# A change to a kernel

A Trainium2 kernel in raw Bass. Each change is traced through the code before it is run; then its result is given, and at the end why.

## The reference

~~~python
import numpy as np
import jax
import jax.numpy as jnp
def _softmax(x, axis=-1):
    return jax.nn.softmax(x, axis=axis)
def _gelu(x):
    return jax.nn.gelu(x, approximate=True)
def _silu(x):
    return jax.nn.silu(x)
def _sigmoid(x):
    return jax.nn.sigmoid(x)
def _layernorm(x, axis=-1, eps=1e-05):
    m = jnp.mean(x, axis=axis, keepdims=True)
    v = jnp.var(x, axis=axis, keepdims=True)
    return (x - m) / jnp.sqrt(v + eps)
def _scatter_add(tgt, idx, src, axis=0):
    return tgt.at[idx].add(src)
def _segment_sum(src, seg, n):
    return jax.ops.segment_sum(src, seg, n)
kernel_name = 'mk_rec_standalone_d1_rec_r8_17ae1a'
def setup_inputs(seed: int=0):
    np.random.seed(seed)
    _w = jnp.asarray
    def _rec_inputs():
        import jax
        import jax.numpy as jnp
        _rk = jax.random.key(seed)
        r_x = -0.000104943 + 0.999951 * jax.random.normal(jax.random.fold_in(_rk, 1), (1024, 24, 1024), jnp.float32)
        return r_x
    r_x = _rec_inputs()
    def _L0_rec_setup():
        import jax, jax.numpy as jnp
        import numpy as np
        B = 1024
        T = 24
        S = 1024
        key = jax.random.key(seed)
        k1, k2, k3, k4, k5 = jax.random.split(key, 5)
        x = jax.random.normal(k1, (B, T, S), dtype=jnp.float32)
        W1 = jax.random.normal(k2, (S, T), dtype=jnp.float32) * (1.0 / np.sqrt(T))
        b1 = jax.random.normal(k3, (S,), dtype=jnp.float32) * 0.01
        W2 = jax.random.normal(k4, (S, S), dtype=jnp.float32) * (1.0 / np.sqrt(S))
        b2 = jax.random.normal(k5, (S,), dtype=jnp.float32) * 0.01
        return {'x': x, 'W1': W1, 'b1': b1, 'W2': W2, 'b2': b2}
    _L0_rec_all = _L0_rec_setup()
    _L0_rec_in = {k: v for k, v in _L0_rec_all.items() if k in ('W1', 'b1', 'W2', 'b2')}
    del _L0_rec_all
    return {'r_x': r_x, 'L0_rec_W1': _L0_rec_in['W1'], 'L0_rec_b1': _L0_rec_in['b1'], 'L0_rec_W2': _L0_rec_in['W2'], 'L0_rec_b2': _L0_rec_in['b2']}
def reference(r_x, L0_rec_W1, L0_rec_b1, L0_rec_W2, L0_rec_b2):
    import jax
    import jax.numpy as jnp
    def _L0_rec_ref(x, W1, b1, W2, b2):
        import jax, jax.numpy as jnp
        import numpy as np
        B = 1024
        T = 24
        S = 1024
        h = jax.nn.sigmoid(jnp.einsum('bts,st->bs', x, W1) + b1)
        return h @ W2.T + b2
    y = _L0_rec_ref(r_x, L0_rec_W1, L0_rec_b1, L0_rec_W2, L0_rec_b2)
    return y
_drawn_inputs = setup_inputs
def setup_inputs(seed=0):
    import zlib
    import numpy as np
    out = dict(_drawn_inputs(seed))
    spreads = {}
    factors = {'L0_rec_b1': 8.0, 'L0_rec_b2': 3.149}
    for name, (base, spread) in spreads.items():
        noise = np.random.default_rng([zlib.crc32(name.encode()), seed]).standard_normal(out[name].shape)
        drawn = base * np.exp(spread * noise) if base else spread * noise
        out[name] = jnp.asarray(drawn.astype(out[name].dtype))
    for name, factor in factors.items():
        out[name] = (out[name] * factor).astype(out[name].dtype)
    return out
~~~

## The kernel

This version passes the check below.

~~~python
from contextlib import ExitStack
import concourse.bass as bass
from concourse import mybir
F32 = mybir.dt.float32
F32R = mybir.dt.float32r
ALU = mybir.AluOpType
ACT = mybir.ActivationFunctionType
P = 128
BANK = 512
STAGES = (
    (0, 0, 4, 0, (2, 3, 5, 7, 9, 11, 13, 15, 17, 18), "keep"),
    (0, 4, 6, 0, (0, 2, 3, 5, 6, 8, 9, 11, 12, 14, 15, 17), "last"),
    (4, 0, 6, 6, (0, 2, 3, 5, 6, 8, 9, 11, 12, 14, 18, 20, 21, 23), "keep"),
    (4, 4, 6, 10, (1, 3, 4, 6, 7, 9, 11, 13), "last"),
)
CUT = 2
NC = 4
def rec_kernel(nc, x, W1, b1, W2, b2, out):
    B, T, S = x.shape
    O = W2.shape[0]
    JT = BANK // P
    SC = S // P
    OH = O // BANK
    NS = len(STAGES)
    LAST = NS - 1
    RING = 5
    NATS = 6
    XBANKS = 6
    REST = 12
    assert (B, T, S, O) == (2 * BANK, 24, 1024, 1024)
    pools = [s[2] for s in STAGES]
    splits = [s[3] for s in STAGES]
    fate = [s[5] for s in STAGES]
    NK0, NK = pools[0], max(pools)
    HALF = JT // 2
    halves = [[(0, CUT), (CUT, JT - CUT)] if r else [(0, JT)] for r in splits]
    loads = [[(t, 0, JT) for t in range(pools[i], T - splits[i])] for i in range(NS)]
    for i in range(NS):
        loads[i] += [(t, *half) for half in halves[i] for t in range(T - splits[i], T) if splits[i]]
    units = []
    for i in range(NS):
        order = []
        for t, row, n in loads[i]:
            if t == T - 2:
                order += [("n", 0, c, row, n) for c in range(NC)]
            order += [("x", t, c, row, n) for c in range(NC)]
        units.append(order)
    first_unit = [sum(len(o) for o in units[:i]) for i in range(NS)]
    UNITS = sum(len(o) for o in units)
    sums = [[(c, *half) for half in halves[i] for c in range(NC)] for i in range(NS)]
    sums[LAST] = [(c, 0, CUT) for c in range(NC)] + [(c, j, 1) for j in range(CUT, JT) for c in range(NC)]
    first_sum = [sum(len(o) for o in sums[:i]) for i in range(NS)]
    TAIL = NC
    OUTS = OH * JT
    kept_at = [OUTS * sum(f == "keep" for f in fate[:i]) for i in range(NS)]
    added_at = [OUTS * sum(f != "keep" for f in fate[:i]) for i in range(NS)]
    SUBS = JT // min(CUT, JT - CUT)
    held, use_end, signals = {}, [], {}
    for i in range(NS):
        for v, (t, row, n) in enumerate(loads[i]):
            if v and n < JT and loads[i][v - 1][2] == n and held[i, loads[i][v - 1][0], loads[i][v - 1][1]][1] + 2 <= JT // n:
                sub = held[i, loads[i][v - 1][0], loads[i][v - 1][1]][1] + 1
            else:
                use_end.append(0)
                sub = 0
            use = len(use_end) - 1
            signals[use % RING, sub] = signals.get((use % RING, sub), 0) + 16
            held[i, t, row] = (use, sub, signals[use % RING, sub])
            use_end[use] = first_unit[i] + units[i].index(("x", t, NC - 1, row, n))
    parts = [(i, k, f) for i in range(NS) for k in range(pools[i]) for f in range(2)]
    first_part = [2 * sum(pools[:i]) for i in range(NS)]
    def sum_turned(i, f):
        return first_unit[i] + max(v for v, u in enumerate(units[i])
                                   if u[0] == "n" and u[3] < (f + 1) * HALF and u[3] + u[4] > f * HALF) + 1
    def sums_made(m):
        return m + 1 - 2 * (parts[m][0] + 1)
    def sum_end(i, p):
        c, row, n = sums[i][p]
        return first_unit[i] + max(v for v, u in enumerate(units[i]) if u[2] == c and u[3] <= row < u[3] + u[4]) + 1
    def sum_of(i, c, j):
        return max(p for p, (sc, row, n) in enumerate(sums[i]) if sc == c and row <= j < row + n)
    def unit_before(i, v):
        c, row, n = units[i][v][2:]
        same = [w for w in range(v) if units[i][w][2] == c and units[i][w][3] < row + n and units[i][w][3] + units[i][w][4] > row]
        return same[-1] if same else None
    x_v = x.rearrange("(j p) t s -> p j t s", p=P)
    out_v = out.rearrange("(j p) o -> p j o", p=P)
    w2_v = W2.rearrange("(h j p) s -> h p j s", p=P, j=JT)
    with ExitStack() as ctx:
        def sb(name, shape, dt=F32):
            return ctx.enter_context(nc.sbuf_tensor(name, shape, dt))
        def sem(name):
            return ctx.enter_context(nc.semaphore(name))
        ring = sb("ring", [P, RING, JT, BANK])
        nat = sb("nat", [P, NATS, HALF, BANK])
        w_hi = sb("w_hi", [P, SC, O], F32R)
        w_lo = sb("w_lo", [P, SC, O], F32R)
        y = sb("y", [P, JT, O])
        acc = sb("acc", [P, NC, BANK])
        h = sb("h", [P, NC, BANK])
        h_hi = sb("h_hi", [P, NC, BANK], F32R)
        h_lo = sb("h_lo", [P, NC, BANK], F32R)
        w1all = sb("w1all", [P, NK, S])
        b2x = sb("b2x", [P, O], F32R)
        ones = sb("ones", [P, P], F32R)
        w1 = sb("w1", [P, SC * T])
        b1row = sb("b1row", [SC, P])
        b1col = sb("b1col", [P, SC])
        ident = sb("ident", [P, P])
        xbank = [ctx.enter_context(nc.psum_tensor(f"xbank{n}", [P, BANK], F32)) for n in range(XBANKS)]
        pbank = [ctx.enter_context(nc.psum_tensor(f"pbank{n}", [P, BANK], F32)) for n in range(2)]
        x_loaded = [[sem(f"x_loaded{n}_{k}") for k in range(SUBS)] for n in range(RING)]
        nat_loaded = [sem(f"nat_loaded{n}") for n in range(NATS)]
        w2_loaded = [sem(f"w2_loaded{n}") for n in range(OH)]
        w1_loaded = sem("w1_loaded")
        b1_loaded = sem("b1_loaded")
        b2_loaded = sem("b2_loaded")
        b2_zeroed = sem("b2_zeroed")
        b2_rounded = sem("b2_rounded")
        b2_ready = sem("b2_ready")
        ones_ready = sem("ones_ready")
        ident_zeroed = sem("ident_zeroed")
        ident_ready = sem("ident_ready")
        set_turned = sem("set_turned")
        set_kept = sem("set_kept")
        w2_turned = sem("w2_turned")
        w_hi_ready = sem("w_hi_ready")
        w_lo_ready = sem("w_lo_ready")
        unit_turned = sem("unit_turned")
        unit_added = sem("unit_added")
        nat_weighed = sem("nat_weighed")
        nat_added = sem("nat_added")
        h_ready = sem("h_ready")
        h_hi_ready = sem("h_hi_ready")
        h_lo_ready = sem("h_lo_ready")
        tail_hi = sem("tail_hi")
        tail_lo = sem("tail_lo")
        out_summed = sem("out_summed")
        part_kept = sem("part_kept")
        y_added = sem("y_added")
        group_stored = [sem(f"group_stored{n}") for n in range(2)]
        stored = sem("stored")
        block = ctx.enter_context(nc.Block())
        def out_half(n):
            j, oh = divmod(n, OH)
            return j, slice(oh * BANK, (oh + 1) * BANK)
        def steps_of(i):
            return 3 * NC + (fate[i] == "keep")
        def part_end(i):
            return first_unit[i] + max(v for v, u in enumerate(units[i]) if u[3] == 0) + 1
        AHEAD = 16
        LATE = 8
        HEAD = OH * CUT * steps_of(LAST)
        STRETCHES = (
            (OUTS * steps_of(0), first_unit[1] + 2 * NC, first_unit[1] + len(units[1]) * 4 // 5),
            (OUTS * steps_of(1), first_unit[2] + 2 * NC, part_end(2) + NC),
            (AHEAD, part_end(2) + 2 * NC, first_unit[3]),
            (OUTS * steps_of(2) - AHEAD - LATE, first_unit[3], part_end(3)),
            (LATE, part_end(3), part_end(3) + 2 * NC),
            (HEAD - REST, part_end(3) + 2 * NC, UNITS),
        )
        tiles_to = [0]
        for order in units:
            for unit in order:
                tiles_to.append(tiles_to[-1] + unit[4])
        def steps_due(u):
            due = 0
            for steps, a, b in STRETCHES:
                if u >= a:
                    due += -(-steps * (tiles_to[min(u + 1, b)] - tiles_to[a]) // (tiles_to[b] - tiles_to[a]))
            return due
        def steps_to(outs):
            return sum(steps_of(g // OUTS) for g in range(outs))
        def out_end(g):
            i, n = divmod(g, OUTS)
            if any(n == OH * row for row, _ in halves[i]):
                return steps_to(g + 1) + 2 * NC + (fate[i] == "keep")
            return steps_to(g + 1)
        def outs_due(u):
            return sum(out_end(g) <= steps_due(u) for g in range((NS - 1) * OUTS + OH * CUT))
        EARLY, SETN = 1 + NK0, 1 + 2 * NK
        SETS = {4 + q: q for q in range(EARLY)}
        SETS.update({38 + 2 * q: EARLY + q for q in range(SETN - EARLY)})
        ROWS = [(0, k) for k in range(NK0)] + [(1, k) for k in range(NK)] + [(0, k) for k in range(NK0, NK)]
        W2S = {14 + 3 * m if m < SC else 58 + 3 * (m - SC): m for m in range(OH * SC)}
        @block.sync
        def _(sp):
            sp.dma_start(w1[:, :].rearrange("p (c t) -> p c t", t=T),
                         W1.rearrange("(c p) t -> p c t", p=P)).then_inc(w1_loaded, 16)
            m = 0
            for i, (j0, c0, _, _, places, _) in enumerate(STAGES):
                for at, (t, row, n) in enumerate(loads[i]):
                    if at in places:
                        s, k, f = parts[m]
                        if m >= NATS and parts[m - NATS][1] < pools[parts[m - NATS][0]] - 1:
                            sp.wait_ge(nat_added, sums_made(m - NATS + 2))
                        elif m >= NATS:
                            sp.wait_ge(unit_turned, sum_turned(parts[m - NATS][0], parts[m - NATS][2]))
                        sj, sc = STAGES[s][0] + HALF * f, STAGES[s][1]
                        sp.dma_start(nat[:, m % NATS, :, :],
                                     x_v[:, sj:sj + HALF, k, sc * P:(sc + NC) * P]).then_inc(nat_loaded[m % NATS], 16)
                        m += 1
                    use, sub, _ = held[i, t, row]
                    if use >= RING and sub == 0:
                        sp.wait_ge(unit_turned, use_end[use - RING] + 1)
                    sp.dma_start(ring[:, use % RING, sub * n:(sub + 1) * n, :],
                                 x_v[:, j0 + row:j0 + row + n, t, c0 * P:(c0 + NC) * P]).then_inc(x_loaded[use % RING][sub], 16)
                    if i == 0 and at == 1:
                        sp.dma_start(y[:, :, :], w2_v[0]).then_inc(w2_loaded[0], 16)
                    if i == 0 and at == 13:
                        sp.wait_ge(w2_turned, SC)
                        sp.dma_start(y[:, :, :], w2_v[1]).then_inc(w2_loaded[1], 16)
            for n in range(OUTS):
                j, cols = out_half(n)
                sp.wait_ge(y_added, added_at[LAST] + n + 1)
                sp.dma_start(out_v[:, JT + j, cols], y[:, j, cols]).then_inc(stored, 16)
            sp.wait_ge(stored, 16 * OUTS)
            sp.wait_ge(group_stored[0], 32)
            sp.wait_ge(group_stored[1], 32)
        @block.tensor
        def _(pe):
            def turn_unit(i, v):
                u = first_unit[i] + v
                kind, t, c, row, n = units[i][v]
                if u >= XBANKS:
                    pe.wait_ge(unit_added, u + 1 - XBANKS)
                end = first_part[i] + 2 * pools[i]
                if kind == "x":
                    use, sub, value = held[i, t, row]
                    if c == 0:
                        pe.wait_ge(x_loaded[use % RING][sub], value)
                elif c == 0:
                    pe.wait_ge(nat_added, sums_made(end - 2 + (row + n - 1) // HALF))
                for a in range(n):
                    if kind == "x":
                        tile = ring[:, use % RING, sub * n + a, c * P:(c + 1) * P]
                    else:
                        tile = nat[:, (end - 2 + (row + a) // HALF) % NATS, (row + a) % HALF, c * P:(c + 1) * P]
                    mm = pe.transpose(xbank[u % XBANKS][:, a * P:(a + 1) * P], tile, ident[:, :])
                mm.then_inc(unit_turned, 1)
            def turn_set(q):
                if q == EARLY:
                    pe.wait_ge(w_lo_ready, SC)
                elif q >= 2:
                    pe.wait_ge(set_kept, q - 1)
                if q == 0:
                    pe.wait_ge(b1_loaded, 16)
                    pe.transpose(pbank[0][:, 0:SC], b1row[:, :], ident[0:SC, 0:SC]).then_inc(set_turned, 1)
                    return
                if q == 1:
                    pe.wait_ge(w1_loaded, 16)
                half, k = ROWS[q - 1]
                for a in range(4):
                    row = w1[:, bass.ds((half * 4 + a) * T + k, 1)].to_broadcast([P, P])
                    mm = pe.transpose(pbank[q % 2][:, a * P:(a + 1) * P], row, ident[:, :])
                mm.then_inc(set_turned, 1)
            def turn_w2(m):
                n, c = divmod(m, SC)
                if c == 0:
                    pe.wait_ge(w2_loaded[n], 16)
                    pe.wait_ge(set_kept, (EARLY, SETN)[n])
                if m >= 2:
                    pe.wait_ge(w_lo_ready, m - 1)
                for j in range(JT):
                    mm = pe.transpose(pbank[m % 2][:, j * P:(j + 1) * P], y[:, j, c * P:(c + 1) * P], ident[:, :])
                mm.then_inc(w2_turned, 1)
            def product_step(step):
                i = max(s for s in range(NS) if steps_to(OUTS * s) <= step)
                per, bias = steps_of(i), int(fate[i] == "keep")
                half = max(r for r, (row, _) in enumerate(halves[i]) if steps_to(OUTS * i) + OH * row * per <= step)
                row = halves[i][half][0]
                k = step - steps_to(OUTS * i) - OH * row * per
                high = 2 * NC + bias
                n, r = divmod(k, per)
                if k < 2 * high:
                    n, r = divmod(k, high)
                elif k < 2 * per:
                    n, r = (k - 2 * high) // NC, high + (k - 2 * high) % NC
                first = n == 0
                n += OH * row
                j, cols = out_half(n)
                if r == 0:
                    if i == 0 and n == 0:
                        pe.wait_ge(w_lo_ready, OH * SC)
                        pe.wait_ge(b2_ready, 1)
                        pe.wait_ge(ones_ready, 1)
                    back, at = divmod(OUTS * i + n - 2, OUTS)
                    if back >= 0 and fate[back] == "keep":
                        pe.wait_ge(part_kept, kept_at[back] + at + 1)
                    if back >= 0 and fate[back] != "keep":
                        pe.wait_ge(y_added, added_at[back] + at + 1)
                rows = slice(j * P, (j + 1) * P)
                if r < bias:
                    pe.matmul(pbank[n % 2][:, :], ones[:, :], b2x[:, cols], start=True, stop=False)
                    return
                if r < high:
                    c, a, w = (r - bias) // 2, h_hi, (w_hi, w_lo)[(r - bias) % 2]
                    if first:
                        pe.wait_ge(h_hi_ready, first_sum[i] + sum_of(i, c, j) + 1)
                else:
                    c, a, w = r - high, h_lo, w_hi
                    if first:
                        pe.wait_ge(h_lo_ready, first_sum[i] + sum_of(i, c, j) + 1)
                mm = pe.matmul(pbank[n % 2][:, :], a[:, c, rows], w[:, STAGES[i][1] + c, cols],
                               start=r == 0, stop=r == per - 1)
                if r == per - 1:
                    mm.then_inc(out_summed, 1)
            pe.wait_ge(ident_ready, 1)
            for i in range(NS):
                for v in range(len(units[i])):
                    turn_unit(i, v)
                    if i == 0 and v in SETS:
                        turn_set(SETS[v])
                    if i == 0 and v in W2S:
                        turn_w2(W2S[v])
                    for step in range(steps_due(first_unit[i] + v - 1), steps_due(first_unit[i] + v)):
                        product_step(step)
            for step in range(steps_due(UNITS - 1), steps_to(OUTS * LAST + OH * CUT)):
                product_step(step)
            for n in range(OH * CUT, OUTS):
                j, cols = out_half(n)
                bank = xbank[(UNITS + n - OH * CUT) % XBANKS]
                pe.wait_ge(unit_added, UNITS - XBANKS + n - OH * CUT + 1)
                for c in range(NC):
                    if n % OH == 0:
                        pe.wait_ge(tail_lo, sum_of(LAST, c, j) - TAIL + 1)
                    for k, (a, w) in enumerate(((h_hi, w_hi), (h_hi, w_lo), (h_lo, w_hi))):
                        mm = pe.matmul(bank[:, :], a[:, c, j * P:(j + 1) * P], w[:, STAGES[LAST][1] + c, cols],
                                       start=c == 0 and k == 0, stop=c == NC - 1 and k == 2)
                mm.then_inc(out_summed, 1)
        @block.vector
        def _(dve):
            def add_unit(i, v):
                u = first_unit[i] + v
                kind, t, c, row, n = units[i][v]
                bank, total = xbank[u % XBANKS][:, :n * P], acc[:, c, row * P:(row + n) * P]
                weight = w1[:, bass.ds((STAGES[i][1] + c) * T + t, 1)]
                dve.wait_ge(unit_turned, u + 1)
                before = unit_before(i, v)
                if before is None:
                    if i > 0:
                        dve.wait_ge(h_ready, first_sum[i - 1] + sum_of(i - 1, c, JT - 1) + 1)
                    nc.vector.tensor_scalar(total, bank, weight, None, ALU.mult).then_inc(unit_added, 1)
                    return
                dve.wait_ge(unit_added, first_unit[i] + before + 1)
                if kind == "n":
                    nc.vector.tensor_tensor(total, bank, total, ALU.add).then_inc(unit_added, 1)
                else:
                    nc.vector.scalar_tensor_tensor(out=total, in0=bank, scalar=weight, in1=total,
                                                   op0=ALU.mult, op1=ALU.add).then_inc(unit_added, 1)
            def split_w2(m):
                n, c = divmod(m, SC)
                cols = slice(n * BANK, (n + 1) * BANK)
                dve.wait_ge(w_hi_ready, m + 1)
                nc.vector.tensor_tensor(w_lo[:, c, cols], pbank[m % 2][:, :], w_hi[:, c, cols].bitcast(F32),
                                        ALU.subtract).then_inc(w_lo_ready, 1)
            def low_part(i, p):
                c, row, n = sums[i][p]
                rows = slice(row * P, (row + n) * P)
                dve.wait_ge(h_hi_ready, first_sum[i] + p + 1)
                nc.vector.tensor_tensor(h_lo[:, c, rows], h[:, c, rows], h_hi[:, c, rows].bitcast(F32),
                                        ALU.subtract).then_inc(h_lo_ready, 1)
            lows = {}
            for i in range(NS):
                if splits[i]:
                    lows.update({part_end(i) + NC + 2 * c: (i, c) for c in range(NC)})
                if i < LAST:
                    lows.update({first_unit[i + 1] + NC + 2 * c: (i, len(sums[i]) - NC + c) for c in range(NC)})
            def add_out(i, n, bank):
                j, cols = out_half(n)
                dve.wait_ge(out_summed, OUTS * i + n + 1)
                dve.wait_ge(part_kept, kept_at[i - 1] + n + 1)
                nc.vector.tensor_tensor(y[:, j, cols], bank[:, :], y[:, j, cols], ALU.add).then_inc(y_added, 1)
            dve.wait_ge(w1_loaded, 16)
            for i in range(NS):
                for v in range(len(units[i])):
                    u = first_unit[i] + v
                    add_unit(i, v)
                    if i == 0 and v - 2 in W2S:
                        split_w2(W2S[v - 2])
                    if u in lows:
                        low_part(*lows[u])
                    for g in range(outs_due(u - 2), outs_due(u - 1)):
                        if fate[g // OUTS] != "keep":
                            add_out(g // OUTS, g % OUTS, pbank[g % 2])
            for p in range(TAIL, len(sums[LAST])):
                c, j, _ = sums[LAST][p]
                rows = slice(j * P, (j + 1) * P)
                dve.wait_ge(h_ready, first_sum[LAST] + p + 1)
                nc.vector.tensor_copy(h_hi[:, c, rows], h[:, c, rows]).then_inc(tail_hi, 1)
                dve.wait_ge(tail_hi, p - TAIL + 1)
                nc.vector.tensor_tensor(h_lo[:, c, rows], h[:, c, rows], h_hi[:, c, rows].bitcast(F32),
                                        ALU.subtract).then_inc(tail_lo, 1)
            for g in range(outs_due(UNITS - 2), OUTS * LAST + OH * CUT):
                add_out(LAST, g - OUTS * LAST, pbank[g % 2])
            for n in range(OH * CUT, OUTS):
                add_out(LAST, n, xbank[(UNITS + n - OH * CUT) % XBANKS])
        @block.scalar
        def _(act):
            act.dma_start(b1row[:, :], b1.rearrange("(c p) -> c p", p=P)).then_inc(b1_loaded, 16)
            for p in (0, 32):
                act.dma_start(h[p:p + 1, 0:OH, :], b2.rearrange("(a h n) -> a h n", a=1, n=BANK)).then_inc(b2_loaded, 16)
            def keep_set(q):
                act.wait_ge(set_turned, q + 1)
                if q == 0:
                    nc.scalar.copy(b1col[:, :], pbank[0][:, 0:SC]).then_inc(set_kept, 1)
                    return
                half, k = ROWS[q - 1]
                nc.scalar.copy(w1all[:, k, half * BANK:(half + 1) * BANK], pbank[q % 2][:, :]).then_inc(set_kept, 1)
            def high_w2(m):
                n, c = divmod(m, SC)
                act.wait_ge(w2_turned, m + 1)
                nc.scalar.copy(w_hi[:, c, n * BANK:(n + 1) * BANK], pbank[m % 2][:, :]).then_inc(w_hi_ready, 1)
            act.wait_ge(b2_loaded, 32)
            act.wait_ge(b2_zeroed, 1)
            for p in (0, 32):
                nc.scalar.copy(b2x[p:p + 1, :].rearrange("a (h n) -> a h n", n=BANK),
                               h[p:p + 1, 0:OH, :]).then_inc(b2_rounded, 1)
            for q in range(EARLY):
                keep_set(q)
            for m in range(SC):
                high_w2(m)
            for q in range(EARLY, SETN):
                keep_set(q)
            for m in range(SC, OH * SC):
                high_w2(m)
            def keep_out(i, n):
                j, cols = out_half(n)
                if i == 2 and n == 0:
                    act.wait_ge(group_stored[0], 32)
                if i == 2 and n == OUTS // 2:
                    act.wait_ge(group_stored[1], 32)
                act.wait_ge(out_summed, OUTS * i + n + 1)
                nc.scalar.copy(y[:, j, cols], pbank[n % 2][:, :]).then_inc(part_kept, 1)
            def store_tile(j):
                act.wait_ge(y_added, OH * (j + 1))
                act.dma_start(out_v[:, j, :], y[:, j, :]).then_inc(group_stored[j // 2], 16)
            def sigmoid(i, p):
                c, row, n = sums[i][p]
                rows = slice(row * P, (row + n) * P)
                act.wait_ge(unit_added, sum_end(i, p))
                nc.scalar.activation(h[:, c, rows], acc[:, c, rows], ACT.Sigmoid,
                                     bias=b1col[:, bass.ds(STAGES[i][1] + c, 1)]).then_inc(h_ready, 1)
                if i < LAST or p < TAIL:
                    act.wait_ge(h_ready, first_sum[i] + p + 1)
                    nc.scalar.copy(h_hi[:, c, rows], h[:, c, rows]).then_inc(h_hi_ready, 1)
            act.wait_ge(set_kept, 1)
            act.wait_ge(b2_ready, 1)
            kept = 0
            for i in range(NS):
                for half, (row, n) in enumerate(halves[i]):
                    if i == 2 and half == 0:
                        store_tile(0)
                        store_tile(1)
                    if i == 3 and half == 0:
                        store_tile(2)
                        store_tile(3)
                    part = [p for p, s in enumerate(sums[i]) if row <= s[1] < row + n]
                    outs = outs_due(sum_end(i, part[0]) - 1)
                    for g in range(kept, outs):
                        if fate[g // OUTS] == "keep":
                            keep_out(g // OUTS, g % OUTS)
                    kept = outs
                    if i > 0:
                        act.wait_ge(h_lo_ready, min(first_sum[i], first_sum[LAST]))
                        act.wait_ge(out_summed, OUTS * (i - 1) + OH * (row + n))
                    for p in part:
                        sigmoid(i, p)
        @block.gpsimd
        def _(pool):
            nc.gpsimd.memset(ident[:, :], 0.0).then_inc(ident_zeroed, 1)
            pool.wait_ge(ident_zeroed, 1)
            nc.gpsimd.affine_select(out=ident[:, :], in_=ident[:, :], compare_op=ALU.not_equal, fill=1.0, base=0,
                                    pattern=[[-1, P]], channel_multiplier=1).then_inc(ident_ready, 1)
            nc.gpsimd.memset(b2x[:, :].bitcast(F32), 0.0).then_inc(b2_zeroed, 1)
            nc.gpsimd.memset(ones[:, :].bitcast(F32), 1.0).then_inc(ones_ready, 1)
            pool.wait_ge(ones_ready, 1)
            pool.wait_ge(b2_zeroed, 1)
            pool.wait_ge(b2_rounded, 2)
            low = b2x[32:33, :].rearrange("a (h n) -> a h n", n=BANK)
            nc.gpsimd.tensor_tensor(low, h[32:33, 0:OH, :], low.bitcast(F32), ALU.subtract).then_inc(b2_ready, 1)
            pool.wait_ge(b2_ready, 1)
            def weigh(m):
                i, k, f = parts[m]
                c0 = STAGES[i][1]
                row = w1all[:, k, c0 * P:(c0 + NC) * P].unsqueeze(1).to_broadcast([P, HALF, NC * P])
                slot = nat[:, m % NATS, :, :]
                pool.wait_ge(nat_loaded[m % NATS], 16 * (m // NATS + 1))
                if k == 0 and f == 0 and i < 3:
                    pool.wait_ge(set_kept, (EARLY, EARLY + NK, SETN)[i])
                nc.gpsimd.tensor_tensor(slot, slot, row, ALU.mult).then_inc(nat_weighed, 1)
            def add_sum(m):
                k = parts[m][1]
                slot = nat[:, m % NATS, :, :]
                pool.wait_ge(nat_weighed, m + 1)
                if k > 1:
                    pool.wait_ge(nat_added, sums_made(m - 2))
                nc.gpsimd.tensor_tensor(slot, slot, nat[:, (m - 2) % NATS, :, :], ALU.add).then_inc(nat_added, 1)
            for m, (_, k, _) in enumerate(parts):
                weigh(m)
                if k > 0:
                    add_sum(m)
_INS = ["r_x", "L0_rec_W1", "L0_rec_b1", "L0_rec_W2", "L0_rec_b2"]
def kernel(**inputs):
    import numpy as np
    import concourse.bacc as bacc
    from concourse.bass_utils import run_bass_kernel_spmd as run
    nc = bacc.Bacc("TRN2", target_bir_lowering=False, num_devices=1)
    arrays, args = {}, []
    for name in _INS:
        a = np.ascontiguousarray(inputs[name])
        arrays[f"in_{name}"] = a
        args.append(nc.dram_tensor(f"in_{name}", a.shape, mybir.dt.from_np(a.dtype), kind="ExternalInput").ap())
    rows, cols = inputs["r_x"].shape[0], inputs["L0_rec_W2"].shape[0]
    args.append(nc.dram_tensor("out_y", (rows, cols), F32, kind="ExternalOutput").ap())
    rec_kernel(nc, *args)
    r = run(nc, [arrays], core_ids=[0])
    return r.results[0]["out_y"]
~~~

## The check

Each version is built for the chip and then run in the instruction-level simulator with its race detector on. The run must end, and the outputs must be finite and agree with the reference within bounds. A version can fail by a data race, a semaphore race, a deadlock, NaN or inf, wrong values, a read of memory that it has not written, or a refusal by the build. The simulator fills memory that was never written with NaN and refuses most reads of bytes that still belong to an earlier tile. The race detector takes semaphore waits and drains, with what follows from them, as order. Queue order serves between TensorE's matmuls and transposes, except in the row-tile case below; on another engine it does not order a compute instruction's write after an earlier compute instruction's read, whatever the distance. It also counts as data races, when nothing orders them, two engines on one PSUM bank and 32-partition quadrant, reads included; two matmuls from different row tiles of one tiling mode into one bank and quadrant; and two Pool instructions in which different Q7 cores both read or both write the same 16 partitions, the cores being counted from each operand's start partition. A wait on an engine's compute instruction covers its earlier compute instructions. Most reads of SBUF or PSUM bytes last written under another tensor's name are refused, padding included.

## Change 1, to the kernel above

~~~diff
--- before.py
+++ after.py
@@ -8,12 +8,11 @@
 P = 128
 BANK = 512
 STAGES = (
-    (0, 0, 4, 0, (2, 3, 5, 7, 9, 11, 13, 15, 17, 18), "keep"),
-    (0, 4, 6, 0, (0, 2, 3, 5, 6, 8, 9, 11, 12, 14, 15, 17), "last"),
-    (4, 0, 6, 6, (0, 2, 3, 5, 6, 8, 9, 11, 12, 14, 18, 20, 21, 23), "keep"),
-    (4, 4, 6, 10, (1, 3, 4, 6, 7, 9, 11, 13), "last"),
+    (0, 0, 4, 0, (2, 3, 5, 7, 9, 11, 12, 13, 15, 16, 17, 18), "keep"),
+    (0, 4, 7, 0, (0, 1, 3, 4, 5, 7, 8, 9, 11, 12, 13, 14, 15, 16), "last"),
+    (4, 0, 7, 6, (0, 1, 3, 4, 5, 7, 8, 9, 10, 12, 14, 17, 19, 21), "keep"),
+    (4, 4, 7, 8, (0, 1, 2, 4, 5, 6, 8, 9, 11, 13), "last"),
 )
-CUT = 2
 NC = 4
 def rec_kernel(nc, x, W1, b1, W2, b2, out):
     B, T, S = x.shape
@@ -24,9 +23,10 @@
     NS = len(STAGES)
     LAST = NS - 1
     RING = 5
-    NATS = 6
-    XBANKS = 6
+    NATS = 7
+    XBANKS = 5
     REST = 12
+    CUT = JT // 2
     assert (B, T, S, O) == (2 * BANK, 24, 1024, 1024)
     pools = [s[2] for s in STAGES]
     splits = [s[3] for s in STAGES]
@@ -41,13 +41,19 @@
     for i in range(NS):
         order = []
         for t, row, n in loads[i]:
-            if t == T - 2:
+            order += [("x", t, c, row, n) for c in range(NC)]
+            if t == T - 1:
                 order += [("n", 0, c, row, n) for c in range(NC)]
-            order += [("x", t, c, row, n) for c in range(NC)]
         units.append(order)
     first_unit = [sum(len(o) for o in units[:i]) for i in range(NS)]
     UNITS = sum(len(o) for o in units)
-    sums = [[(c, *half) for half in halves[i] for c in range(NC)] for i in range(NS)]
+    PAIRS = [(0, CUT), (CUT, JT - CUT)]
+    sums = []
+    for i in range(NS):
+        if splits[i]:
+            sums.append([(c, *pair) for pair in PAIRS for c in range(NC)])
+        else:
+            sums.append([(c, *pair) for c in range(NC) for pair in PAIRS])
     sums[LAST] = [(c, 0, CUT) for c in range(NC)] + [(c, j, 1) for j in range(CUT, JT) for c in range(NC)]
     first_sum = [sum(len(o) for o in sums[:i]) for i in range(NS)]
     TAIL = NC
@@ -97,7 +103,6 @@
         w_lo = sb("w_lo", [P, SC, O], F32R)
         y = sb("y", [P, JT, O])
         acc = sb("acc", [P, NC, BANK])
-        h = sb("h", [P, NC, BANK])
         h_hi = sb("h_hi", [P, NC, BANK], F32R)
         h_lo = sb("h_lo", [P, NC, BANK], F32R)
         w1all = sb("w1all", [P, NK, S])
@@ -109,6 +114,7 @@
         ident = sb("ident", [P, P])
         xbank = [ctx.enter_context(nc.psum_tensor(f"xbank{n}", [P, BANK], F32)) for n in range(XBANKS)]
         pbank = [ctx.enter_context(nc.psum_tensor(f"pbank{n}", [P, BANK], F32)) for n in range(2)]
+        hbank = ctx.enter_context(nc.psum_tensor("hbank", [P, BANK], F32))
         x_loaded = [[sem(f"x_loaded{n}_{k}") for k in range(SUBS)] for n in range(RING)]
         nat_loaded = [sem(f"nat_loaded{n}") for n in range(NATS)]
         w2_loaded = [sem(f"w2_loaded{n}") for n in range(OH)]
@@ -146,6 +152,10 @@
             return j, slice(oh * BANK, (oh + 1) * BANK)
         def steps_of(i):
             return 3 * NC + (fate[i] == "keep")
+        def h_held(i, p):
+            n = sums[i][p][2]
+            at = (first_sum[i] + p) % 2 if n == CUT else (p - TAIL) % JT
+            return hbank[:, at * n * P:(at + 1) * n * P]
         def part_end(i):
             return first_unit[i] + max(v for v, u in enumerate(units[i]) if u[3] == 0) + 1
         AHEAD = 16
@@ -196,6 +206,8 @@
                             sp.wait_ge(nat_added, sums_made(m - NATS + 2))
                         elif m >= NATS:
                             sp.wait_ge(unit_turned, sum_turned(parts[m - NATS][0], parts[m - NATS][2]))
+                        if m == NATS - 1:
+                            sp.wait_ge(b2_ready, 1)
                         sj, sc = STAGES[s][0] + HALF * f, STAGES[s][1]
                         sp.dma_start(nat[:, m % NATS, :, :],
                                      x_v[:, sj:sj + HALF, k, sc * P:(sc + NC) * P]).then_inc(nat_loaded[m % NATS], 16)
@@ -276,7 +288,6 @@
                     n, r = divmod(k, high)
                 elif k < 2 * per:
                     n, r = (k - 2 * high) // NC, high + (k - 2 * high) % NC
-                first = n == 0
                 n += OH * row
                 j, cols = out_half(n)
                 if r == 0:
@@ -295,11 +306,11 @@
                     return
                 if r < high:
                     c, a, w = (r - bias) // 2, h_hi, (w_hi, w_lo)[(r - bias) % 2]
-                    if first:
+                    if n % (OH * CUT) == 0:
                         pe.wait_ge(h_hi_ready, first_sum[i] + sum_of(i, c, j) + 1)
                 else:
                     c, a, w = r - high, h_lo, w_hi
-                    if first:
+                    if n % (OH * CUT) == 0:
                         pe.wait_ge(h_lo_ready, first_sum[i] + sum_of(i, c, j) + 1)
                 mm = pe.matmul(pbank[n % 2][:, :], a[:, c, rows], w[:, STAGES[i][1] + c, cols],
                                start=r == 0, stop=r == per - 1)
@@ -323,8 +334,10 @@
                 pe.wait_ge(unit_added, UNITS - XBANKS + n - OH * CUT + 1)
                 for c in range(NC):
                     if n % OH == 0:
-                        pe.wait_ge(tail_lo, sum_of(LAST, c, j) - TAIL + 1)
+                        pe.wait_ge(tail_hi, sum_of(LAST, c, j) - TAIL + 1)
                     for k, (a, w) in enumerate(((h_hi, w_hi), (h_hi, w_lo), (h_lo, w_hi))):
+                        if n % OH == 0 and k == 2:
+                            pe.wait_ge(tail_lo, sum_of(LAST, c, j) - TAIL + 1)
                         mm = pe.matmul(bank[:, :], a[:, c, j * P:(j + 1) * P], w[:, STAGES[LAST][1] + c, cols],
                                        start=c == 0 and k == 0, stop=c == NC - 1 and k == 2)
                 mm.then_inc(out_summed, 1)
@@ -357,15 +370,18 @@
             def low_part(i, p):
                 c, row, n = sums[i][p]
                 rows = slice(row * P, (row + n) * P)
-                dve.wait_ge(h_hi_ready, first_sum[i] + p + 1)
-                nc.vector.tensor_tensor(h_lo[:, c, rows], h[:, c, rows], h_hi[:, c, rows].bitcast(F32),
+                dve.wait_ge(h_ready, first_sum[i] + p + 1)
+                nc.vector.tensor_tensor(h_lo[:, c, rows], h_held(i, p), h_hi[:, c, rows].bitcast(F32),
                                         ALU.subtract).then_inc(h_lo_ready, 1)
             lows = {}
             for i in range(NS):
-                if splits[i]:
-                    lows.update({part_end(i) + NC + 2 * c: (i, c) for c in range(NC)})
-                if i < LAST:
-                    lows.update({first_unit[i + 1] + NC + 2 * c: (i, len(sums[i]) - NC + c) for c in range(NC)})
+                for p in range(len(sums[i]) if i < LAST else TAIL):
+                    c, row, _ = sums[i][p]
+                    if splits[i] and row == 0:
+                        u = part_end(i) + 1 + 2 * c
+                    else:
+                        u = first_unit[i + 1] + c
+                    lows.setdefault(u, []).append((i, p))
             def add_out(i, n, bank):
                 j, cols = out_half(n)
                 dve.wait_ge(out_summed, OUTS * i + n + 1)
@@ -378,8 +394,8 @@
                     add_unit(i, v)
                     if i == 0 and v - 2 in W2S:
                         split_w2(W2S[v - 2])
-                    if u in lows:
-                        low_part(*lows[u])
+                    for piece in lows.get(u, ()):
+                        low_part(*piece)
                     for g in range(outs_due(u - 2), outs_due(u - 1)):
                         if fate[g // OUTS] != "keep":
                             add_out(g // OUTS, g % OUTS, pbank[g % 2])
@@ -387,9 +403,7 @@
                 c, j, _ = sums[LAST][p]
                 rows = slice(j * P, (j + 1) * P)
                 dve.wait_ge(h_ready, first_sum[LAST] + p + 1)
-                nc.vector.tensor_copy(h_hi[:, c, rows], h[:, c, rows]).then_inc(tail_hi, 1)
-                dve.wait_ge(tail_hi, p - TAIL + 1)
-                nc.vector.tensor_tensor(h_lo[:, c, rows], h[:, c, rows], h_hi[:, c, rows].bitcast(F32),
+                nc.vector.tensor_tensor(h_lo[:, c, rows], h_held(LAST, p), h_hi[:, c, rows].bitcast(F32),
                                         ALU.subtract).then_inc(tail_lo, 1)
             for g in range(outs_due(UNITS - 2), OUTS * LAST + OH * CUT):
                 add_out(LAST, g - OUTS * LAST, pbank[g % 2])
@@ -399,7 +413,7 @@
         def _(act):
             act.dma_start(b1row[:, :], b1.rearrange("(c p) -> c p", p=P)).then_inc(b1_loaded, 16)
             for p in (0, 32):
-                act.dma_start(h[p:p + 1, 0:OH, :], b2.rearrange("(a h n) -> a h n", a=1, n=BANK)).then_inc(b2_loaded, 16)
+                act.dma_start(nat[p:p + 1, NATS - 1, :, :], b2.rearrange("(a h n) -> a h n", a=1, n=BANK)).then_inc(b2_loaded, 16)
             def keep_set(q):
                 act.wait_ge(set_turned, q + 1)
                 if q == 0:
@@ -415,7 +429,7 @@
             act.wait_ge(b2_zeroed, 1)
             for p in (0, 32):
                 nc.scalar.copy(b2x[p:p + 1, :].rearrange("a (h n) -> a h n", n=BANK),
-                               h[p:p + 1, 0:OH, :]).then_inc(b2_rounded, 1)
+                               nat[p:p + 1, NATS - 1, :, :]).then_inc(b2_rounded, 1)
             for q in range(EARLY):
                 keep_set(q)
             for m in range(SC):
@@ -438,12 +452,19 @@
             def sigmoid(i, p):
                 c, row, n = sums[i][p]
                 rows = slice(row * P, (row + n) * P)
+                bias = b1col[:, bass.ds(STAGES[i][1] + c, 1)]
                 act.wait_ge(unit_added, sum_end(i, p))
-                nc.scalar.activation(h[:, c, rows], acc[:, c, rows], ACT.Sigmoid,
-                                     bias=b1col[:, bass.ds(STAGES[i][1] + c, 1)]).then_inc(h_ready, 1)
-                if i < LAST or p < TAIL:
-                    act.wait_ge(h_ready, first_sum[i] + p + 1)
-                    nc.scalar.copy(h_hi[:, c, rows], h[:, c, rows]).then_inc(h_hi_ready, 1)
+                tail = i == LAST and p >= TAIL
+                nc.scalar.activation(h_hi[:, c, rows], acc[:, c, rows], ACT.Sigmoid,
+                                     bias=bias).then_inc(tail_hi if tail else h_hi_ready, 1)
+                g = first_sum[i] + p
+                if tail and p - TAIL >= JT:
+                    act.wait_ge(tail_lo, p - TAIL - JT + 1)
+                elif tail:
+                    act.wait_ge(h_lo_ready, first_sum[LAST] + TAIL)
+                elif g >= 2:
+                    act.wait_ge(h_lo_ready, g - 1)
+                nc.scalar.activation(h_held(i, p), acc[:, c, rows], ACT.Sigmoid, bias=bias).then_inc(h_ready, 1)
             act.wait_ge(set_kept, 1)
             act.wait_ge(b2_ready, 1)
             kept = 0
@@ -462,7 +483,6 @@
                             keep_out(g // OUTS, g % OUTS)
                     kept = outs
                     if i > 0:
-                        act.wait_ge(h_lo_ready, min(first_sum[i], first_sum[LAST]))
                         act.wait_ge(out_summed, OUTS * (i - 1) + OH * (row + n))
                     for p in part:
                         sigmoid(i, p)
@@ -478,7 +498,7 @@
             pool.wait_ge(b2_zeroed, 1)
             pool.wait_ge(b2_rounded, 2)
             low = b2x[32:33, :].rearrange("a (h n) -> a h n", n=BANK)
-            nc.gpsimd.tensor_tensor(low, h[32:33, 0:OH, :], low.bitcast(F32), ALU.subtract).then_inc(b2_ready, 1)
+            nc.gpsimd.tensor_tensor(low, nat[32:33, NATS - 1, :, :], low.bitcast(F32), ALU.subtract).then_inc(b2_ready, 1)
             pool.wait_ge(b2_ready, 1)
             def weigh(m):
                 i, k, f = parts[m]
~~~

### Trace

1. The hunks, in order.
- `STAGES`: pools become 4, 7, 7, 7, the stage 3 split becomes 8, the `places` lists are new, and the global `CUT` is removed.
- `NATS = 7`, `XBANKS = 5`, `CUT = JT // 2 = 2`.
- The "n" units move to after `t == T - 1`. `sums` of unsplit stages become half-width pieces, ordered by `c` and then by pair.
- The SBUF tensor `h` is removed, and the PSUM tensor `hbank` is added.
- `h_held(i, p)` returns a column slice of `hbank`.
- SP waits on `b2_ready` before part `NATS - 1`.
- The PE waits on `h_hi_ready` and `h_lo_ready` now apply at `n % 4 == 0`.
- The PE tail waits on `tail_hi`, then on `tail_lo` at `k == 2`.
- `low_part` waits on `h_ready` and reads `h_held`; `lows` is rescheduled.
- The DVE tail loses its copy and reads `h_held`.
- `b2` is staged in `nat[:, 6]`, read by ACT and Pool.
- `sigmoid` issues two activations, into `h_hi` and into `h_held`, with new waits on `h_lo_ready` and `tail_lo`.
- ACT's stage-level wait on `h_lo_ready` is removed.

2. Space. In PSUM, 5 `xbank` + 2 `pbank` + 1 `hbank` = 8 banks, exactly the supply. In SBUF per partition, `nat` grows from 24576 to 28672 bytes, `w1all` grows from 24576 to 28672, and `h` (8192) leaves. The net change is 0 bytes.

3. Counts. `parts` has 2·(4+7+7+7) = 50 entries, and `places` has 12+14+14+10 = 50. The loads per stage are 20, 17, 11+12 = 23 and 9+16 = 25, against largest places of 18, 16, 21 and 13, so every part is issued. `EARLY` = 5, `SETN` = 15, and `ROWS` has 4+7+3 = 14 = `SETN - 1` entries. The late sets sit at v = 38..56, `turn_w2(8)` at 58 and `turn_w2(15)` at 79, with its split at 81. Stage 0 has 80+4 = 84 units, so all of these are issued.

4. Can stage 0 stall?
- m = 6 (place 12) waits for `b2_ready`, which depends only on the prologues of ACT and Pool.
- m = 7 waits for `nat_added >= sums_made(2)` = 1, and m = 11 waits for `sums_made(6)` = 5; each needs only parts issued earlier.
- The "n" units at v = 80 wait for `sums_made(7)` = 6, which needs part 7, loaded at place 13.
- m = 13 reuses the slot of part 6 and waits for `unit_turned >= sum_turned(0, 0)` = 84. It is issued in stage 1, after every stage 0 load.
- `turn_set(5)` at v = 38 waits for `w_lo_ready >= 8`, which DVE gives after unit 37.
- With five banks, PE waits for `unit_added >= u - 4`, which DVE reaches.

The run gets to the end of stage 0.

5. Does part 6 overwrite the `b2` staging too early? The DMA writes `nat[p:p+1, 6, :, :]`, shape [1, 2, 512], matching the source view. The readers are two ACT copies (`b2_rounded`) and the Pool subtract, which waits for `b2_rounded >= 2` and raises `b2_ready`. The line `sp.wait_ge(b2_ready, 1)` at m = 6 covers all three readers.

6. Operands. `low_part` has one PSUM tensor input and one SBUF input. The Trainium skill, "PSUM — Partial Sum Buffer", allows VectorE one tensor input from PSUM and allows ScalarE 4-byte writes into PSUM; `hbank` is fp32. The activation into `h_hi` is a ScalarE write of float32r, the same output type as the removed copy. Whether the builder treats `Sigmoid` differently there, the Trainium skill does not say. The read of `h_hi` in `low_part` is covered by the wait on `h_ready`, whose instruction follows the `h_hi` activation on ACT.

7. The layout of `hbank`. `sums[0]` = (0,0,2), (0,2,2), (1,0,2), (1,2,2), and so on, with g = p. With n = 2, `at = g % 2`: even g uses columns 0:256 and odd g uses 256:512. Both lie in one 2 KiB bank, on all 128 partitions.

8. The first trips on `hbank`.
- ACT, g = 0 and g = 1: each waits for `unit_added >= sum_end` = 81 and writes its half, so `h_ready` becomes 1 and then 2.
- DVE: `lows[84]` = [(0,0), (0,1)], since both have c = 0 and `u = first_unit[1] + c`. `add_unit(1, 0)` has no unit before it and waits for `h_ready >= sum_of(0, 0, 3) + 1` = 2. Both low parts therefore follow ACT's writes 0 and 1, and that pair is ordered.
- DVE `low_part(0, 0)` reads 0:256 and raises `h_lo_ready` to 1. `low_part(0, 1)` waits for `h_ready >= 2`, already met, and reads 256:512.
- ACT, g = 2: it waits for `unit_added >= 82`, writes `h_hi`, runs `act.wait_ge(h_lo_ready, g - 1)` with value 1, and writes `hbank[:, 0:256]`.

9. Is ACT's write g = 2 ordered against DVE's read in `low_part(0, 1)`? ACT knows of DVE's progress up to unit 81 and `low_part(0, 0)`, both of which precede `low_part(0, 1)`; the value 2 is not awaited. DVE knows of ACT's progress up to `h_ready` = 2, which is g = 1; its next wait, `h_ready >= 4` in `add_unit(1, 1)`, comes after the read. ACT has no other wait between g = 1 and g = 2: the `keep_out` range lies before the loop over `part`, and `i > 0` is false. Both instructions are released by the completion of `low_part(0, 0)`.

The bytes are disjoint, but the bank and quadrants are the same. The same skill page states that a ScalarE write and a VectorE read on one bank and quadrant collide even at disjoint columns, and that guarding must go by bank. The check counts two engines on one bank and quadrant as a data race. No edge joins the pair on any schedule.

10. Later trips. g = 3 waits for 2, and `low_part(0, 2)` comes after `add_unit(1, 1)` with `h_ready >= 4`, so that pair is ordered. g = 4 waits for 3 while `low_part(0, 3)` reads the other half, which repeats the fault. In the tail, the slots are 128 columns wide. ACT's write at p = 5 waits only for `h_lo_ready >= first_sum[LAST] + 4`, while DVE reads slot 0 after `h_ready` of p = 4, so the last trips carry the same conflict.

11. The remaining places.
- The PE waits at n = 0 and n = 4 cover row pairs 0-1 and 2-3 through `sum_of`.
- The removed ACT wait protected `h`, which is gone. It also protected `h_hi` against DVE's read, and `out_summed` still covers that, because those matmuls waited for `h_lo_ready`.
- At the stage 0 to 1 boundary, ACT's g = 2c+2 and g = 2c+3 need low parts issued after `add_unit(1, c)`, and `add_unit(1, c+1)` needs them in turn. This is a chain and not a cycle.
- In the tail, `tail_hi` and `tail_lo` each count 8 increments from a single engine.

12. Weighing. Space and counts hold, and no cycle appears before the end of stage 0. The first fault met is the unordered pair on `hbank` at the start of stage 1: ScalarE writing columns 0:256 for g = 2 while VectorE reads 256:512 in `low_part(0, 1)`. It is present on every schedule and comes ahead of any possible stall in stages 2 and 3, which were traced only in part. The forecast is a data race in the form of a PSUM bank conflict.

Verdict before the run: it fails with a data race (chance of passing: 4 in 100).

### Result

The version failed with a data race.

~~~text
PsumBankConflict: PSUM bank conflict (core 0): Activation WRITE(hbank) and the earlier DVE READ(hbank) both use PSUM bank 7, partitions 0-31, and nothing orders them: the earlier instruction is DVE instruction #103 and engine Activation is only synchronized with DVE instructions through #102.
Prior Instruction I-2949 : DVE TensorTensor wait:S[h_ready]>=2 out=[dt.float32r@h_lo_set+256:[[2048, 128], [1, 256]]] in=[dt.float32@hbank_set+256:[[512, 128], [1, 256]], dt.float32@h_hi_set+256:[[2048, 128], [1, 256]]] op=AluOpType.subtract  update:S[h_lo_ready]++1
Current Instruction I-3985 : ACT Activation wait:S[h_lo_ready]>=1 out=[dt.float32@hbank_set:[[512, 128], [1, 256]]] in=[dt.float32@acc_set+512:[[2048, 128], [1, 256]], dt.float32@b1col_set+1:[[8, 128], [1, 1]], 1, 0] func=ActivationFunctionType.Sigmoid  update:S[h_ready]++1
~~~

## Trying a fix

Step 9 found this fault: DVE instruction #103 is `low_part(0, 1)`, reading `hbank` from column 256, and the Activation write waits only for `h_lo_ready` 1, the g = 2 case. Step 10 names some of the repeats, tail included. Writes and reads must alternate as whole groups.

~~~diff
--- before.py
+++ after.py
@@ -371,5 +371,5 @@
                 c, row, n = sums[i][p]
                 rows = slice(row * P, (row + n) * P)
-                dve.wait_ge(h_ready, first_sum[i] + p + 1)
+                dve.wait_ge(h_ready, first_sum[i] + p - p % 2 + 2)
                 nc.vector.tensor_tensor(h_lo[:, c, rows], h_held(i, p), h_hi[:, c, rows].bitcast(F32),
                                         ALU.subtract).then_inc(h_lo_ready, 1)
@@ -403,5 +403,5 @@
                 c, j, _ = sums[LAST][p]
                 rows = slice(j * P, (j + 1) * P)
-                dve.wait_ge(h_ready, first_sum[LAST] + p + 1)
+                dve.wait_ge(h_ready, first_sum[LAST] + p - (p - TAIL) % JT + JT)
                 nc.vector.tensor_tensor(h_lo[:, c, rows], h_held(LAST, p), h_hi[:, c, rows].bitcast(F32),
                                         ALU.subtract).then_inc(tail_lo, 1)
@@ -460,9 +460,9 @@
                 g = first_sum[i] + p
                 if tail and p - TAIL >= JT:
-                    act.wait_ge(tail_lo, p - TAIL - JT + 1)
+                    act.wait_ge(tail_lo, (p - TAIL) // JT * JT)
                 elif tail:
                     act.wait_ge(h_lo_ready, first_sum[LAST] + TAIL)
                 elif g >= 2:
-                    act.wait_ge(h_lo_ready, g - 1)
+                    act.wait_ge(h_lo_ready, g - g % 2)
                 nc.scalar.activation(h_held(i, p), acc[:, c, rows], ACT.Sigmoid, bias=bias).then_inc(h_ready, 1)
             act.wait_ge(set_kept, 1)
~~~

ACT fills both halves of `hbank`, or all four tail slots, before DVE reads any; the next group waits for all those reads. `add_unit(1, 0)` needs `h_ready` 2, which g = 1 reaches without a low part, so no cycle forms there. In split stages the paired sums are complete before their low parts. The main risk is a fault in stages 2 and 3 that the first one hid; the counts traced there hold. Chance of passing: 86 in 100.

The patched version passed the check.

The run confirms that `hbank` is ordered on the simulator, through the tail; the patched version was not run on a chip. The patch cures the fault and keeps the two halves and four tail slots. It gives up overlap between them: `low_part(2, 0)` now waits for the write of g = 17, and each tail subtraction for its whole group. "Writes and reads must alternate as whole groups": they need only be ordered, whatever the grouping. No hunk was tested alone, and the code shows no further place to mend.

## Why change 1 failed

The rule comes from the Trainium skill, "PSUM — Partial Sum Buffer": ScalarE and VectorE on one bank and quadrant collide even at disjoint columns. On the chip an overlap of such a write and read ends with status 1004 and mostly wrong data in the read; the page reports that a write colliding only with a read landed intact. Before the change these values lay in the SBUF tensor `h`, where no bank is shared.

The trace in hindsight. Steps 8 and 9 decided it and named the reported pair, with both wait values.

Step 9 has two false remarks that do not touch the finding. "Both instructions are released by the completion of `low_part(0, 0)`": I-2949 waits only on `h_ready >= 2` and follows that instruction by queue position. "its next wait, `h_ready >= 4` in `add_unit(1, 1)`": that unit first waits for `unit_turned >= 86`.

The first result settles the doubt of step 6: the build accepted `Sigmoid` into float32r, and also the eight banks of step 2. The patched version settles the doubt of step 12: it ran to the end with waits that ask at least as much as those of the failing version, so stages 2 and 3 held no stall.

To carry over. When a buffer moves from SBUF into slices of one PSUM bank that ScalarE writes and VectorE reads, check the order in both directions by bank and quadrant: each write against every read of any slice, and each read against the writes of the other slices, not only against those of its own slice. The same holds for accesses by any two of TensorE, ScalarE and VectorE to one bank and quadrant, two reads included.
